# A change to a kernel

A Trainium2 kernel in raw Bass. Each change is traced through the code before it is run; then its result is given, and at the end why.

## The inputs

From the reference program:

~~~python
kernel_name = 'mk_macaron_d1_jaxref_r4_4761e6'
_drawn_inputs = setup_inputs
def setup_inputs(seed: int=0):
    np.random.seed(seed)
    _w = jnp.asarray
    def _L0_attn_setup():
        import jax, jax.numpy as jnp
        import numpy as np
        H = 256
        B_SZ = 4
        L = 512
        key = jax.random.key(seed)
        ks = jax.random.split(key, 7)
        s_in = 1.0 / np.sqrt(H)
        x = jax.random.normal(ks[0], (B_SZ, L, H), dtype=jnp.float32)
        W_proj = jax.random.uniform(ks[1], (4 * H, H), minval=-s_in, maxval=s_in, dtype=jnp.float32)
        W_delta = jax.random.uniform(ks[2], (H, H), minval=-s_in, maxval=s_in, dtype=jnp.float32)
        b_delta = jax.random.uniform(ks[3], (H,), minval=-s_in, maxval=s_in, dtype=jnp.float32)
        A = 0.02 * jax.random.normal(ks[4], (1, 1, H), dtype=jnp.float32)
        Bp = 0.02 * jax.random.normal(ks[5], (1, H, 1), dtype=jnp.float32)
        D = jnp.ones((1,), dtype=jnp.float32)
        return {'x': x, 'W_proj': W_proj, 'A': A, 'Bp': Bp, 'D': D, 'W_delta': W_delta, 'b_delta': b_delta}
    _L0_attn_in = _L0_attn_setup()
    def _L0_ffn_setup():
        import math
        import jax, jax.numpy as jnp
        import numpy as np
        CAPACITY_FACTOR = 1.25
        key = jax.random.key(seed)
        ks = jax.random.split(key, 5)
        B, S, H, F, E = (4, 1024, 256, 256, 32)
        scale_in = 1.0 / math.sqrt(H)
        scale_mid = 1.0 / math.sqrt(F)
        return {'x': jax.random.normal(ks[0], (B, S, H), dtype=jnp.float32), 'w_router': jax.random.normal(ks[1], (H, E), dtype=jnp.float32) * scale_in, 'w_gate': jax.random.normal(ks[2], (E, H, F), dtype=jnp.float32) * scale_in, 'w_up': jax.random.normal(ks[3], (E, H, F), dtype=jnp.float32) * scale_in, 'w_down': jax.random.normal(ks[4], (E, F, H), dtype=jnp.float32) * scale_mid}
    _L0_ffn_in = _L0_ffn_setup()
    _d = {'L0_attn_x': _L0_attn_in['x'], 'L0_attn_W_proj': _L0_attn_in['W_proj'], 'L0_attn_A': _L0_attn_in['A'], 'L0_attn_Bp': _L0_attn_in['Bp'], 'L0_attn_D': _L0_attn_in['D'], 'L0_attn_W_delta': _L0_attn_in['W_delta'], 'L0_attn_b_delta': _L0_attn_in['b_delta'], 'L0_ffn_w_router': _L0_ffn_in['w_router'], 'L0_ffn_w_gate': _L0_ffn_in['w_gate'], 'L0_ffn_w_up': _L0_ffn_in['w_up'], 'L0_ffn_w_down': _L0_ffn_in['w_down']}
    _x0 = _d['L0_attn_x']
    _d['L0_attn_x'] = jax.random.normal(jax.random.fold_in(jax.random.key(seed), 1), (8, 2048, 256), dtype=_x0.dtype)
    del _x0
    return _d
def setup_inputs(seed=0):
    import zlib
    import numpy as np
    out = dict(_drawn_inputs(seed))
    spreads = {}
    factors = {}
    for name, (base, spread) in spreads.items():
        noise = np.random.default_rng([zlib.crc32(name.encode()), seed]).standard_normal(out[name].shape)
        drawn = base * np.exp(spread * noise) if base else spread * noise
        out[name] = jnp.asarray(drawn.astype(out[name].dtype))
    for name, factor in factors.items():
        out[name] = (out[name] * factor).astype(out[name].dtype)
    return out
~~~

## The kernel

This version passes the check below. Parts that the changes do not touch are left out, as marked.

~~~python
from contextlib import ExitStack
import concourse.bass as bass
from concourse import mybir
ALU = mybir.AluOpType
ACT = mybir.ActivationFunctionType
AX = mybir.AxisListType.X
F32 = mybir.dt.float32
F32R = mybir.dt.float32r
BF16 = mybir.dt.bfloat16
U32 = mybir.dt.uint32
P = 128
H = 256
# ... lines 13 to 15 left out
BATCH, SEQ = 8, 2048
T = BATCH * SEQ
NT = T // P
TB = SEQ // P
# ... lines 20 to 23 left out
NC = TB // CH
NU = BATCH * NC
# ... lines 26 to 35 left out
def apart(eng):
    eng.sem_inc(PASSED[eng.engine], 1)
class Count:
    def __init__(self, sem, credit=0):
        self.sem, self.credit = sem, credit
    def at(self, n):
        assert n + self.credit >= 1
        return n + self.credit
    def grant(self, eng):
        eng.sem_inc(self.sem, self.credit)
class Links:
    def __init__(self, sem):
        self.sem, self.n = sem, 0
# ... lines 49 to 51 left out
def macaron(nc, x, w_proj0, w_delta_t, w_c, w_c_t, w_r_t, a_vec, b_vec, d_vec, b_delta,
            w_router, w_gate, w_up, w_down, c_f32, c_bf16, c_u32, out):
    with ExitStack() as ctx:
        names = [0]
        def sb(shape, dt=F32, stack=ctx, name="t"):
            names[0] += 1
            return stack.enter_context(nc.sbuf_tensor(f"{name}_{names[0]}", shape, dt))
        def sem(name):
            names[0] += 1
            return ctx.enter_context(nc.semaphore(f"{name}_{names[0]}"))
# ... lines 62 to 67 left out
        slots2 = nc.dram_tensor("slots2", [DROP, RW], F32, kind="Internal").ap()
        ps = ctx.enter_context(nc.psum_tensor("ps", [P, 8, 512], F32))
        NF = 128 + 32 + 8 + ET
        CF = sb([P, NF], name="cf")
        CB = sb([P, 256], BF16, name="cb")
        TOK = sb([P, NT], U32, name="tok")
        WR = sb([P, HC, E], name="wr")
        WA = sb([P, 8, H], F32R, name="wa")
        EMPTY = sb([P, E, ET], U32, name="empty")
        FR = 10
        NFILL = DROP // (P * FR)
        ZERO = sb([P, FR * RW], name="zero")
        zeroed = sem("zeroed")
        filled = [sem(f"filled{k}") for k in range(2)]
        IDENT = CF[:, 0:128]
        REV = CF[:, 128:160]
        NHALF = CF[:, 160:168]
        PLACE = CF[:, 168:168 + ET]
        LATER = CB[:, 0:128]
        ONES = CB[:, 128:256]
        def mid(ap, n):
# ... lines 89 to 94 stand in the diff
            loaded = [sem(f"x_in{k}") for k in range(4 * XR)]
            stored = [sem(f"x_out{k}") for k in range(4 * XR)]
            def __init__(self, turn, src, dst):
                self.first = turn * NQ4
                self.src = src.rearrange("(q j p) d -> q p j d", p=P, j=4)
                self.dst = dst.rearrange("(q j p) d -> q p j d", p=P, j=4)
            def pair(self, n):
                b = (n + 2 * self.first) // NC % XR
                return self.X[:, b, CH * n % TB:CH * n % TB + CH, :]
            def tile(self, k):
                return self.X[:, (k + 4 * self.first) // TB % XR, k % TB, :]
            def quarter(self, q):
                return self.X[:, (q + self.first) // 4 % XR, 4 * (q % 4):4 * (q % 4) + 4, :]
            def load(self, sp, q):
                use, slot = divmod(q + self.first, self.SLOTS)
                if use:
                    sp.wait_ge(self.stored[slot], 16 * use)
                sp.dma_start(self.quarter(q), self.src[q]).then_inc(self.loaded[slot], 16)
            def arrived(self, eng, q):
                use, slot = divmod(q + self.first, self.SLOTS)
                eng.wait_ge(self.loaded[slot], 16 * (use + 1))
# ... lines 116 to 122 left out
        class Tail:
            def __init__(self, stack, tag, rows_ring, own, turn_banks, logit_banks, count_bank, raw_bank, spare_bank, groups, stream, slots):
                self.bt, self.bl, self.bc, self.br = turn_banks, logit_banks, count_bank, raw_bank
                self.banks = [spare_bank if lo else logit_banks[t % len(logit_banks)] for t, lo, hi in CHOICES]
                self.groups, self.stream, self.slots, self.xr = groups, stream, slots, rows_ring
                self.own = own
                self.group_of = [g for g, (lo, hi) in enumerate(groups) for _ in range(lo, hi)]
# ... lines 130 to 133 left out
                self.rb, self.nb, self.ve, self.mn = (s([P, RR, TB]) for _ in range(4))
                self.s1, self.s2 = s([P, RR, TB]), s([P, RR, TB])
                self.xn = s([P, rows_ring, TB, RW], F32, "xn")
                self.xt = s([P, 2, HC, 2 * CH, P])
                self.lt = s([P, 2, P])
                self.d = s([P, TB, E])
                self.cand = s([P, TB, E])
                self.oh = s([P, 2, E * (TB + 1)], BF16)
                self.sums = s([P, 2, E * (TB + 1)], BF16)
                self.small = s([P, 2, 9, TB])
                self.slot = s([P, rows_ring, TB], U32)
                self.stats_in = count(f"{tag}_bn")
# ... lines 146 to 155 left out
                self.evac = count(f"{tag}_evac", 3)
# ... lines 157 to 168 left out
                self.scattered = [sem(f"{tag}_scattered{k}") for k in range(rows_ring)]
# ... lines 170 to 178 left out
            def dve_stats(self, dve, n):
# ... lines 180 to 183 left out
                ins.then_inc(self.stats_in.sem, 1)
            def dve_aggr(self, dve, g):
                lo, hi = self.groups[g]
                dve.wait_ge(self.rdone.sem, self.rdone.at(g - 1))
                dve.wait_ge(self.stats_in.sem, self.stats_in.at(hi))
# ... lines 189 to 194 left out
            def pool_rstd(self, pool, g):
                lo, hi = self.groups[g]
                t, r, n = lo // NC, lo // NC % RR, CH * (hi - lo)
                k = slice(CH * lo % TB, CH * lo % TB + n)
                if lo % NC == 0:
                    pool.wait_ge(self.ready.sem, self.ready.at(min(t - 3, BATCH - 2)))
# ... lines 201 to 221 left out
            def dve_moments(self, dve, g):
                lo, hi = self.groups[g]
                r, n = lo // NC % RR, CH * (hi - lo)
                k = slice(CH * lo % TB, CH * lo % TB + n)
                if self.own and g - 2 < self.own:
                    dve.wait_ge(self.rdone.sem, self.rdone.at(g - 1))
                dve.wait_ge(self.stats_in.sem, self.stats_in.at(hi))
# ... lines 229 to 236 left out
            def act_rstd(self, act, g):
                lo, hi = self.groups[g]
                t, r, n = lo // NC, lo // NC % RR, CH * (hi - lo)
                k = slice(CH * lo % TB, CH * lo % TB + n)
                if lo % NC == 0:
                    act.wait_ge(self.ready.sem, self.ready.at(min(t - 3, BATCH - 2)))
# ... lines 243 to 249 left out
            def dve_factors(self, dve, g):
                lo, hi = self.groups[g]
                t, r, n = lo // NC, lo // NC % RR, CH * (hi - lo)
                k = slice(CH * lo % TB, CH * lo % TB + n)
# ... lines 254 to 264 left out
                dve.wait_ge(self.rdone.sem, self.rdone.at(g + 1))
                dve.tensor_scalar(self.s2[:, r, k], self.nb[:, r, k], 0.5, None,
                                  ALU.mult).then_inc(self.scaled.sem, 1)
            def pool_base(self, pool, n):
                t = n // NC
                pool.wait_ge(self.normed.sem, self.normed.at(n + 1))
                pool.wait_ge(self.scaled.sem, self.scaled.at(self.group_of[n] + 1))
                apart(pool)
                for j in range(CH):
                    k = CH * n % TB + j
                    x_t = self.stream.tile(CH * n + j)
                    ins = nc.gpsimd.tensor_scalar(x_t, x_t, self.s1[:, t % RR, k:k + 1], self.s2[:, t % RR, k:k + 1],
                                                  ALU.mult, ALU.add)
                ins.then_inc(self.based.sem, 1)
            def pool_scatter(self, pool, c, u, bound):
                t, lo, hi = CHOICES[c]
                tiles = (lo + 2 * u, lo + 2 * u + 1)
                pool.wait_ge(self.ready.sem, self.ready.at(c + 1))
                apart(pool)
                for k in tiles:
                    nc.gpsimd.indirect_dma_start(
                        out=self.slots, out_offset=bass.IndirectOffsetOnAxis(ap=self.slot[:, t % self.xr, k:k + 1], axis=0),
                        in_=self.xn[:, t % self.xr, k, :], in_offset=None, bounds_check=bound, oob_is_err=False,
                    ).then_inc(self.scattered[t % self.xr], 16)
            def all_scattered(self, sp):
                for k in range(self.xr):
                    sp.wait_ge(self.scattered[k], 16 * TB * len(range(k, BATCH, self.xr)))
            def act_setup(self, act):
                self.evac.grant(act)
                self.kept.grant(act)
                self.normed.grant(act)
            def act_norm(self, act, n):
                t = n // NC
                if n % NC == 0 and t >= self.xr:
                    act.wait_ge(self.scattered[t % self.xr], 16 * TB * (t // self.xr))
                act.wait_ge(self.rdone.sem, self.rdone.at(self.group_of[n] + 1))
                apart(act)
                for j in range(CH):
                    k = CH * n % TB + j
                    ins = act.activation(self.xn[:, t % self.xr, k, 0:H], self.stream.tile(CH * n + j), ACT.Identity,
                                         bias=self.nb[:, t % RR, k:k + 1], scale=self.rb[:, t % RR, k:k + 1])
                ins.then_inc(self.normed.sem, 1)
            def act_evac(self, act, n):
                p, o = n // 2, n % 2 * CH
                act.wait_ge(self.turned.sem, self.turned.at(n + 1))
                act.wait_ge(self.raw.sem, self.raw.at(p - 1))
                act.copy(self.xt[:, p % 2, :, o:o + CH, :],
                         ps[:, self.bt[n % len(self.bt)], :].rearrange("p (a b c) -> p a b c", a=HC, b=CH)
                         ).then_inc(self.evac.sem, 1)
            def act_keep(self, act, p):
                act.wait_ge(self.raw.sem, self.raw.at(p + 1))
                act.wait_ge(self.logits.sem, self.logits.at(p - 1))
                act.copy(self.lt[:, p % 2, :], ps[:, self.br, 0:P]).then_inc(self.kept.sem, 1)
            def act_base(self, act, n):
# ... lines 319 to 324 left out
                for j in range(CH):
                    k = CH * n % TB + j
# ... lines 327 to 337 left out
            def pe_turn(self, pe, n):
                pe.wait_ge(self.normed.sem, self.normed.at(n + 1))
                pe.wait_ge(self.evac.sem, self.evac.at(n + 1 - len(self.bt)))
                for j in range(CH):
                    for h in range(HC):
                        o = (h * CH + j) * P
                        ins = pe.transpose(ps[:, self.bt[n % len(self.bt)], o:o + P],
                                           self.xn[:, n // NC % self.xr, CH * n % TB + j, h * P:(h + 1) * P], IDENT)
                ins.then_inc(self.turned.sem, 1)
            def pe_raw(self, pe, p):
                pe.wait_ge(self.evac.sem, self.evac.at(2 * p + 2))
                pe.wait_ge(self.kept.sem, self.kept.at(p))
                for h in range(HC):
                    for i in range(2 * CH):
                        ins = pe.matmul(ps[E * i:E * i + E, self.br, 0:P], WR[:, h, :], self.xt[:, p % 2, h, i, :],
                                        start=(h == 0), stop=(h == HC - 1))
                ins.then_inc(self.raw.sem, 1)
            def pe_logits(self, pe, p):
# ... lines 356 to 362 left out
                pe.transpose(ps[:, self.banks[c], o:o + P], self.lt[:, p % 2, :], IDENT).then_inc(self.logits.sem, 1)
            def pe_count(self, pe, c):
# ... lines 365 to 368 left out
                ct = ps[:, self.bc, 0:n * E].rearrange("p (e t) -> p e t", t=n)
                pe.matmul(ct, ONES, self.rows(self.sums, c)[:, :, 1:], start=True, stop=False, skip_group_check=True)
                pe.matmul(ct, LATER, self.rows(self.oh, c)[:, :, 1:], start=False, stop=True,
                          skip_group_check=True).then_inc(self.cnt.sem, 1)
            def pe_total(self, pe):
# ... lines 374 to 376 left out
                pe.matmul(ps[:, self.bc, 0:E], ONES, self.rows(self.sums, c)[:, :, CHOICES[c][2] - CHOICES[c][1]], start=True,
                          stop=True).then_inc(self.total, 1)
            def dve_empty(self, dve):
# ... lines 380 to 382 left out
                dve.tensor_tensor(free, mid(PLACE, E), last(ps[:, self.bc, 0:E], ET), ALU.is_ge).then_inc(links.sem, 1)
# ... lines 384 to 387 left out
            def post(self, dve, c, step):
# ... lines 389 to 394 left out
                lg = ps[:, self.banks[c], :].rearrange("p (t e) -> p t e", e=E)[:, tiles]
                ct = ps[:, self.bc, 0:n * E].rearrange("p (e t) -> p e t", t=n)
                mx, rr, se, gt, ci, acc, t1, t2, std = (s[:, k, 0:n] for k in range(9))
                row = self.xn[:, t % self.xr, tiles]
# ... lines 399 to 418 left out
                if step == 3:
                    dve.tensor_tensor(std, self.ve[:, t % RR, tiles], self.rb[:, t % RR, tiles], ALU.mult)
                    dve.tensor_scalar(row[:, :, R_B], self.mn[:, t % RR, tiles], -1.0, None, ALU.mult)
                    dve.tensor_copy(row[:, :, R_ID].bitcast(U32), TOK[:, TB * t + lo:TB * t + hi])
                if step == 4:
                    dve.wait_ge(self.expd.sem, self.expd.at(c + 1))
                    dve.reduce_sum(se, d, AX).then_inc(links.sem, 1)
                    dve.wait_ge(links.sem, links.next())
                    dve.tensor_scalar(row[:, :, R_A], std, 0.5, None, ALU.add)
                    dve.reciprocal(gt, se).then_inc(links.sem, 1)
                    dve.wait_ge(links.sem, links.next())
                if step == 5:
                    dve.wait_ge(self.cnt.sem, self.cnt.at(c + 1))
                    dve.tensor_tensor(counted, oh[:, :, 1:], ct, ALU.mult).then_inc(self.cread.sem, 1)
                    dve.wait_ge(self.cread.sem, self.cread.at(c + 1))
                    dve.reduce_sum(ci, counted.rearrange("p e t -> p t e"), AX).then_inc(links.sem, 1)
                    dve.wait_ge(links.sem, links.next())
                if step == 6:
                    dve.tensor_scalar(acc, ci, float(CAP), None, ALU.is_le)
                    dve.scalar_tensor_tensor(t1, rr, float(-CAP), ci, ALU.mult, ALU.add).then_inc(links.sem, 1)
                    dve.wait_ge(links.sem, links.next())
                    dve.scalar_tensor_tensor(t2, t1, float(DROP - 1 - BIG), acc, ALU.add, ALU.mult).then_inc(links.sem, 1)
                    dve.scalar_tensor_tensor(row[:, :, R_G], gt, 0.5, acc, ALU.mult, ALU.mult)
                    dve.wait_ge(links.sem, links.next())
# ... lines 443 to 448 stand in the diff
        WC, WCT = sb([P, HC, H], name="wc"), sb([P, HC, H], name="wct")
        VEC = sb([P, 6, HC], name="vec")
        s_att = sem("p3_w_in")
        ET_ROWS = "(e k p) d -> e p k d"
        GR = 3
        XG = sb([P, GR, ET, RW], name="xg")
        xg_in = [sem(f"e_xg_in{r}") for r in range(GR)]
        xg_first = sem("e_xg_first_tiles")
        def first_rows(sp, slots, e):
            rows = slots.rearrange(ET_ROWS, p=P, k=ET)
            sp.dma_start(XG[:, e % GR, 0:2], rows[e % E, :, 0:2]).then_inc(xg_first, 16)
            sp.dma_start(XG[:, e % GR, 2:ET], rows[e % E, :, 2:ET]).then_inc(xg_in[e % GR], 16)
            sp.dma_start(XG[:, (e + 1) % GR], rows[(e + 1) % E]).then_inc(xg_in[(e + 1) % GR], 16)
        def first_weights(sp, e):
            for k, v in enumerate(w_views):
                sp.dma_start(WRAW[:, 2 * k:2 * k + 2, :], v[e % E]).then_inc(w_in, 16)
        def fill(sp, k, slots, n):
            rows = slots.rearrange("(n p k) d -> n p (k d)", p=P, k=FR)
            sp.dma_start(rows[n], ZERO[:]).then_inc(filled[k], 16)
        CHOICES = ([(t, 0, TB) for t in range(BATCH - 2)] + [(BATCH - 2, 0, TB // 2), (BATCH - 2, TB // 2, TB)]
                   + [(BATCH - 1, 0, TB // 2), (BATCH - 1, TB // 2, 3 * TB // 4), (BATCH - 1, 3 * TB // 4, TB)])
        FRESH = {n: sb([P, E * (n + 1)], BF16, name="fresh") for n in sorted({hi - lo for t, lo, hi in CHOICES})}
        s_fresh = sem("fresh")
        def choices(S, at):
            return [c for c, (t, lo, hi) in enumerate(CHOICES) if NC * t + at - (TB - hi) // CH == S]
        def choice_of(n):
            return next(c for c, (t, lo, hi) in enumerate(CHOICES) if NC * t + lo // CH <= n < NC * t + hi // CH)
        def batches(S, at):
            return [t for t in range(BATCH) if NC * t + at == S]
        def route():
            with ExitStack() as st:
                stream = Stream(0, x, x1_rows)
                groups = []
                for t in range(BATCH):
                    w = 2 if t in (0, BATCH - 1) else 4
# ... lines 484 to 486 left out
                PARTS = [(0, 1, 3, 4) if t < BATCH - 1 else (0, 1, 2, 3) for t, lo, hi in CHOICES]
# ... lines 488 to 490 left out
                def put(S, lag):
                    return [n for n in (S - lag, S - lag - GAP) if 0 <= n < NU and place(n) + lag == S]
# ... lines 493 to 503 left out
                def _(sp):
# ... lines 505 to 509 left out
                    sp.dma_start(CB[:], c_bf16).then_inc(s_const, 16)
# ... lines 511 to 515 left out
                    sp.wait_ge(zeroed, 1)
                    stream.load(sp, 4)
                    stream.load(sp, 5)
                    for n in range(NFILL):
                        fill(sp, 0, slots1, n)
                        if n % 3 != 1 and 6 + n * 2 // 3 < 4 * XR:
                            stream.load(sp, 6 + n * 2 // 3)
                    for q in range(NQ4):
                        stream.store(sp, q, tail.based)
                        if q >= 2 and q - 2 + 4 * XR < NQ4:
                            stream.load(sp, q - 2 + 4 * XR)
                    for dst, src in ((WC, w_c), (WCT, w_c_t)):
                        sp.dma_start(dst[:], src.rearrange("(a p) e -> p a e", p=P)).then_inc(s_att, 16)
                    for k, v in enumerate((a_vec, b_vec, b_delta)):
                        sp.dma_start(VEC[:, k, :], v).then_inc(s_att, 16)
                    first_weights(sp, 0)
                    stream.all_stored(sp)
                    tail.all_scattered(sp)
                    first_rows(sp, slots1, 0)
                @block.gpsimd
                def _(pool):
                    nc.gpsimd.memset(ZERO[:], 0.0).then_inc(zeroed, 1)
# ... lines 538 to 543 stand in the diff
                                t, lo, hi = CHOICES[c]
                                if 2 * u < hi - lo:
# ... lines 546 to 551 stand in the diff
                    tail.based.grant(act)
                    nc.scalar.preload_act_table_set("natural_log_exp_and_others")
                    for S in range(-2, NU + GAP + 22):
                        for g, (lo, hi) in enumerate(groups):
                            if place(lo) + max(-3, 1 - lead[g]) == S:
                                tail.act_rstd(act, g)
                        for c in chosen(S, POST + 2):
                            tail.act_exp(act, c)
                        for n in put(S, 0):
                            tail.act_norm(act, n)
                        for n in put(S, 2):
                            tail.act_evac(act, n)
                        for n in put(S, 6):
                            if n % 2 == 0:
                                tail.act_keep(act, n // 2)
                        for n in put(S, BASE):
                            tail.act_base(act, n)
                @block.vector
                def _(dve):
                    for n, mask in FRESH.items():
                        dve.memset(mask[:], 1.0).then_inc(s_fresh, 1)
# ... lines 573 to 578 left out
                    for S in range(-2, NU + GAP + 22):
# ... lines 580 to 593 left out
                        if S == 5:
                            dve.wait_ge(s_const, 64)
                            dve.wait_ge(s_prep, 1)
                            dve.tensor_copy(WT[:], ps[:, 7, :].rearrange("p (a b) -> p a b", a=2)).then_inc(s_prepd, 1)
# ... lines 598 to 607 left out
                    tail.dve_empty(dve)
                @block.tensor
                def _(pe):
                    pe.wait_ge(s_const, 64)
                    tail.pe_setup(pe)
                    for S in range(NU + GAP + 22):
                        if S == 4:
                            pe.wait_ge(s_w, 64)
                            for kh in range(HC):
                                for j in range(HC):
                                    ins = pe.matmul(ps[:, 7, kh * H:(kh + 1) * H], WIN[:, j, kh * P:(kh + 1) * P],
                                                    WIN[:, 2 + j, :], start=(j == 0), stop=(j == HC - 1))
                            ins.then_inc(s_prep, 1)
                        for c in chosen(S, POST + 2):
                            tail.pe_count(pe, c)
                        for n in put(S, 0):
                            tail.pe_turn(pe, n)
                        for n in put(S, 4):
                            if n % 2 == 0:
                                tail.pe_raw(pe, n // 2)
                        for n in put(S, 7):
# ... lines 629 to 634 stand in the diff
        whi = count("e_whi")
        wlo = count("e_wlo", 1)
        masked = count("e_id_masked")
        oidx = count("e_oidx")
        based = count("e_base")
        turned = count("e_turned")
        xhi = count("e_xhi")
        xlo = count("e_xlo", 2)
        gu = count("e_gu", 4)
        silu = count("e_silu")
        hm = count("e_h", 2)
        hhi = count("e_hhi")
        hlo = count("e_hlo", 2)
        yd = count("e_y", 2 * NQ)
        ysum = count("e_ysum", 2)
        def experts(turn, slots, rows):
            with ExitStack() as st:
                first, end = turn * E, turn * E + E
                WS = sb([P, 2, 2, 6, F], F32R, st, "ws")
                XS = sb([P, 2, HC, CAP], F32R, st, "xs")
                SG = sb([P, 2, SL], F32, st, "sg")
# ... lines 656 to 663 left out
                def _(sp):
# ... lines 665 to 690 left out
                def _(pool):
# ... lines 692 to 707 left out
                def _(act):
# ... lines 709 to 713 left out
                    def x_hi(e, q):
# ... lines 715 to 717 left out
                        o = ps[:, q % 2, :].rearrange("p (a b) -> p a b", a=HC)[:, :, 0:widths[q]]
# ... lines 719 to 743 left out
                    for e in range(first, end):
                        more = e + 1 < end
                        for m in range(4):
                            act.wait_ge(gu.sem, gu.at(4 * e + m + 1))
                            act.wait_ge(hm.sem, hm.at(4 * e + m - 1))
                            act.activation(SG[:, m % 2, :], ps[:, 2 + 2 * (m % 2), 0:SL],
# ... lines 750 to 760 left out
                def _(dve):
# ... lines 762 to 769 left out
                    def x_lo(e, q):
                        dve.wait_ge(xhi.sem, xhi.at(NQ * e + q + 1))
                        o = ps[:, q % 2, :].rearrange("p (a b) -> p a b", a=HC)[:, :, 0:widths[q]]
# ... lines 773 to 793 left out
                    def y_sum(e, q):
# ... lines 795 to 798 left out
                        for j in range(widths[q] // P):
                            k = 2 * q + j
                            ins = dve.scalar_tensor_tensor(
                                YS[:, e % YR, k, :], ps[:, 6 + (NQ * e + q) % 2, j * H:(j + 1) * H],
# ... lines 803 to 809 left out
                    for e in range(first, end):
                        more = e + 1 < end
                        for m in range(4):
                            dve.wait_ge(silu.sem, silu.at(4 * e + m + 1))
                            dve.wait_ge(hlo.sem, hlo.at(4 * e + m - 1))
                            dve.tensor_tensor(HF[:, m % 2, :], ps[:, 3 + 2 * (m % 2), 0:SL], SG[:, m % 2, :],
# ... lines 816 to 833 left out
                def _(pe):
                    if turn == 0:
                        for c in (gu, yd):
                            c.grant(pe)
                    def turn_in(e, quads):
                        if e == first:
                            pe.wait_ge(xg_first, 16 * (turn + 1))
                        elif quads[0] == 0:
                            pe.wait_ge(xg_in[e % GR], 16 * (e // GR + 1))
                        for q in quads:
                            if e == first and q == 1:
                                pe.wait_ge(xg_in[e % GR], 16 * (e // GR + 1))
                            pe.wait_ge(xlo.sem, xlo.at(NQ * e + q - 1))
                            if q == 1:
                                pe.wait_ge(xlo.sem, xlo.at(NQ * e))
                            for j in range(widths[q] // P):
                                for h in range(HC):
                                    o = h * 2 * P + j * P
                                    ins = pe.transpose(ps[:, q % 2, o:o + P],
                                                       XG[:, e % GR, 2 * q + j, h * P:(h + 1) * P], IDENT)
                            ins.then_inc(turned.sem, 1)
                    def product(dst, left, right):
                        terms = [(a, b, k) for k in range(HC) for a, b in ((0, 0), (0, 1), (1, 0))]
# ... lines 857 to 862 stand in the diff
                        r = e % 2
                        pe.wait_ge(wlo.sem, wlo.at(3 * e + 2))
                        for m in range(4):
                            c, f = divmod(m, 2)
                            pe.wait_ge(xlo.sem, xlo.at(NQ * e + (2, NQ)[c]))
                            pe.wait_ge(hm.sem, hm.at(4 * e + m - 1))
                            for n in range(2):
                                ins = product(
                                    ps[:, 2 + 2 * (m % 2) + n, 0:SL],
                                    lambda a, k: WS[:, r, a, 2 * n + k, f * P:(f + 1) * P],
                                    lambda b, k: XS[:, b, k, SL * c:SL * c + SL],
                                )
                            ins.then_inc(gu.sem, 1)
                        if more:
                            turn_in(e + 1, range(2))
                        pe.wait_ge(wlo.sem, wlo.at(3 * e + 3))
                        for q in range(NQ):
                            if q == 2 and more:
                                turn_in(e + 1, range(2, NQ))
                            pe.wait_ge(hlo.sem, hlo.at(4 * e + 2 * (2 * P * q + widths[q] > SL) + 2))
                            pe.wait_ge(ysum.sem, ysum.at(NQ * e + q - 1))
                            for j in range(widths[q] // P):
                                ins = product(
                                    ps[:, 6 + (NQ * e + q) % 2, j * H:(j + 1) * H],
# ... lines 887 to 890 left out
        def attention():
            with ExitStack() as st:
                BG, BX, BY, BC = 0, 1, 3, 7
# ... lines 894 to 899 left out
                RA, NA, VEA, MNA = (s([P, 2, TB]) for _ in range(4))
                BSA, MVA = s([P, 2, 4, 6]), s([P, 2, 4, 2])
                XA = s([P, TB, H + 1])
# ... lines 903 to 911 left out
                stats_in = count("a_bn")
# ... lines 913 to 937 left out
                SPREAD = [t < BATCH - 3 for t, lo, hi in CHOICES]
                POST_AT = [(15, 16, 17, 19, 20, 20, 21) if wide else (15, 16, 16, 17, 17, 19, 19) if t < BATCH - 2
                           else (15, 16, 16, 17, 17, 17, 17) for wide, (t, lo, hi) in zip(SPREAD, CHOICES)]
                COUNT_AT = [19 if t < BATCH - 2 else 17 for t, lo, hi in CHOICES]
# ... lines 942 to 945 left out
                FIRST, LAST = A_STATS, NU + 20
                def at(S, lag):
                    return [S - lag] if 0 <= S - lag < NU else []
                @block.sync
                def _(sp):
# ... lines 951 to 960 left out
                @block.gpsimd
                def _(pool):
                    tail.pool_setup(pool)
                    tail.based.grant(pool)
                    bound = pool.to_reg(DROP - 1)
                    rstd.grant(pool)
                    def a_rstd(p):
                        a, r = p // 4, p // 4 % 2
                        if p % 4 == 0:
                            pool.wait_ge(normed.sem, normed.at(NC * (a - 1)))
                        pool.wait_ge(stats.sem, stats.at(p + 1))
                        apart(pool)
                        k = slice(4 * (p % 4), 4 * (p % 4) + 4)
                        nc.gpsimd.tensor_scalar(VEA[:, r, k], MVA[:, p % 2, :, 1], EPS, None, ALU.add)
                        nc.gpsimd.tensor_scalar(MNA[:, r, k], MVA[:, p % 2, :, 0], -1.0, None,
                                                ALU.mult).then_inc(a_links.sem, 1)
                        pool.wait_ge(a_links.sem, a_links.next())
                        apart(pool)
                        nc.gpsimd.tensor_tensor(RA[:, r, k], VEA[:, r, k], NHALF[:, 0:4],
                                                ALU.pow).then_inc(a_links.sem, 1)
                        pool.wait_ge(a_links.sem, a_links.next())
# ... lines 982 to 987 stand in the diff
                                a_rstd(n // 2)
                        for u in reversed(range(NC)):
# ... lines 990 to 995 stand in the diff
                        for n in at(S, RES + 1):
                            if n % 2 == 1 and n // 2 < tail.own:
                                tail.pool_rstd(pool, n // 2)
                @block.scalar
                def _(act):
                    tail.act_setup(act)
                    normed.grant(act)
                    da_done.grant(act)
                    nc.scalar.preload_act_table_set("natural_log_exp_and_others")
                    act.wait_ge(s_att, 80)
                    act.wait_ge(s_set, 2)
                    def a_norm(n):
                        a, c = n // NC, n % NC
                        if a >= 1:
                            act.wait_ge(b_turned.sem, b_turned.at(n - NC + 1))
                        act.wait_ge(rstd.sem, rstd.at(n // 2 + 1))
                        apart(act)
                        for j in range(CH):
                            k = CH * c + j
                            ins = act.activation(XA[:, k, 0:H], stream.tile(CH * n + j), ACT.Identity,
                                                 bias=NA[:, a % 2, k:k + 1], scale=RA[:, a % 2, k:k + 1])
                        ins.then_inc(normed.sem, 1)
                    def x_hi(n):
                        act.wait_ge(b_turned.sem, b_turned.at(n + 1))
                        act.wait_ge(residual_done.sem, residual_done.at(n - 2))
                        act.copy(XS[:, n % 3, 0].rearrange("p a b -> p (a b)"), ps[:, BX, :]).then_inc(x_hi_done.sem, 1)
                    def softplus(n):
# ... lines 1023 to 1025 left out
                        for h in range(HC):
                            ins = act.activation(AB[:, n % 2, h, :], ps[:, BZ[n % 2], h * CT:(h + 1) * CT], ACT.Abs,
# ... lines 1028 to 1061 left out
                    for n in range(NU - NC, NU):
                        tail.act_base(act, n)
                @block.vector
                def _(dve):
# ... lines 1066 to 1073 left out
                    def a_stats(p):
# ... lines 1075 to 1077 left out
                        ins.then_inc(stats_in.sem, 1)
                    def a_aggr(p):
                        dve.wait_ge(rstd.sem, rstd.at(p - 1))
                        dve.wait_ge(stats_in.sem, stats_in.at(p + 1))
# ... lines 1082 to 1085 left out
                    def a_sums(a):
                        dve.wait_ge(gram_done.sem, gram_done.at(NC * a + NC))
                        dve.tensor_copy(GS[:], ps[:, BG, 0:NG]).then_inc(gram_read.sem, 1)
                    def a_factors(a):
                        dve.wait_ge(sums_done.sem, sums_done.at(a + 1))
                        dve.wait_ge(residual_done.sem, residual_done.at(NC * (a - 1)) if a >= 1 else 1)
                        sums = ps[:, BC, :]
# ... lines 1093 to 1111 left out
                    def x_lo(n):
                        dve.wait_ge(x_hi_done.sem, x_hi_done.at(n + 1))
                        dve.tensor_tensor(XS[:, n % 3, 1].rearrange("p a b -> p (a b)"), ps[:, BX, :],
                                          XS[:, n % 3, 0].bitcast(F32).rearrange("p a b -> p (a b)"),
                                          ALU.subtract).then_inc(x_lo_done.sem, 1)
                    def softplus(n):
                        dve.wait_ge(log_done.sem, log_done.at(n + 1))
                        for h in range(HC):
                            ins = dve.scalar_tensor_tensor(AB[:, n % 2, h, :], ps[:, BZ[n % 2], h * CT:(h + 1) * CT],
# ... lines 1121 to 1131 left out
                    def x_new(n):
                        dve.wait_ge(residual_done.sem, residual_done.at(n + 1))
                        x_t = stream.pair(n).rearrange("p a b -> p (a b)")
                        dve.tensor_tensor(x_t, x_t, ps[:, BY, :], ALU.add).then_inc(x_added.sem, 1)
# ... lines 1136 to 1157 left out
                            if n % 2 == 0:
                                a_stats(n // 2)
                        for n in at(S, RES):
                            dve.wait_ge(x_added.sem, x_added.at(n + 1))
                            apart(dve)
                            tail.dve_stats(dve, n)
                        for n in at(S, A_STATS):
                            if n % 2 == 0:
                                a_aggr(n // 2)
                        for n in at(S, RES):
                            if n % 2 == 1:
                                if n // 2 < tail.own:
                                    tail.dve_aggr(dve, n // 2)
                                else:
                                    tail.dve_moments(dve, n // 2)
                        for part in (3, 4, 5, 6, 1, 2, 0):
                            chosen(S, part, False)
                        for part in (4, 6, 1, 2, 3, 0):
                            chosen(S, part, True)
                    tail.dve_empty(dve)
                @block.tensor
                def _(pe):
# ... lines 1180 to 1185 stand in the diff
                        if c == 0 and a >= 1:
                            pe.wait_ge(gram_read.sem, gram_read.at(a))
                        for j in range(CH):
                            x_c = XA[:, CH * c + j, :]
                            first = c == 0 and j == 0
                            end = c == NC - 1 and j == CH - 1
                            pe.matmul(ps[:, BG, 0:H + 1], x_c[:, 0:P], x_c, start=first, stop=end,
                                      skip_group_check=True)
                            ins = pe.matmul(ps[:, BG, H + 1:NG], x_c[:, P:H], x_c[:, P:H + 1], start=False, stop=end,
                                            skip_group_check=True)
                        ins.then_inc(gram_done.sem, 1)
                    def sums(a):
                        pe.wait_ge(gram_read.sem, gram_read.at(a + 1))
                        if a >= 1:
                            pe.wait_ge(tail.kept.sem, tail.kept.at(4 * a - 3))
                        if a >= 3:
                            pe.wait_ge(tail.cread.sem, tail.cread.at(a - 2))
                        pe.transpose(ps[:, BC, 0:P], GS[:, P:H], IDENT)
                        for h in range(HC):
                            for k in range(HC):
                                ins = pe.matmul(ps[:, BC, P + h:P + h + 1], WCT[:, k, h * P:(h + 1) * P],
# ... lines 1207 to 1209 left out
                    def turn(n):
                        pe.wait_ge(normed.sem, normed.at(n + 1))
                        pe.wait_ge(x_lo_done.sem, x_lo_done.at(n))
                        for h in range(HC):
                            for j in range(CH):
                                o = h * CT + j * P
                                ins = pe.transpose(ps[:, BX, o:o + P], XA[:, CH * n % TB + j, h * P:(h + 1) * P], IDENT)
                        ins.then_inc(b_turned.sem, 1)
                    terms = [(a, b, k) for k in range(HC) for a, b in ((0, 0), (0, 1), (1, 0))]
                    def delta(n):
                        pe.wait_ge(x_lo_done.sem, x_lo_done.at(n + 1))
                        pe.wait_ge(softplus_done.sem, softplus_done.at(n - 1))
                        for h in range(HC):
                            for i, (a, b, k) in enumerate(terms):
                                ins = pe.matmul(ps[:, BZ[n % 2], h * CT:(h + 1) * CT],
# ... lines 1225 to 1227 left out
                    def residual(n):
# ... lines 1229 to 1234 left out
                        for j in range(CH):
                            for i, (a, b, k) in enumerate(terms):
                                pe.matmul(ps[:, BY, j * H:(j + 1) * H], XS[:, n % 3, a, k, j * P:(j + 1) * P],
                                          WA[:, 4 + 2 * b + k, :], start=(i == 0), stop=False, skip_group_check=True)
                            for i, src in enumerate((YT, CC)):
                                for h in range(HC):
                                    ins = pe.matmul(ps[:, BY, j * H + h * P:j * H + (h + 1) * P],
# ... lines 1242 to 1245 left out
                    def counts(S, wide):
                        for c in parts(S, COUNT_AT):
                            if SPREAD[c] == wide:
                                pe.wait_ge(sums_read.sem, sums_read.at(min(CHOICES[c][0] + 3, BATCH)))
                                pe.wait_ge(tail.kept.sem, tail.kept.at(min((S - LOGIT - 2) // 2 + 1, NU // 2)))
                                tail.pe_count(pe, c)
                    for S in range(FIRST, LAST):
                        counts(S, False)
                        for n in at(S, RES):
                            residual(n)
                        for n in at(S, TURN):
                            turn(n)
                        for a in batches(S, 1):
                            sums(a)
                        for n in at(S, DELTA):
                            delta(n)
                        counts(S, True)
                        for n in at(S, LOGIT + 1):
                            if n % 2 == 1:
                                tail.pe_logits(pe, n // 2)
                        for n in at(S, LOGIT):
                            if n % 2 == 1:
                                for a in batches(S, 2):
                                    pe.wait_ge(sums_read.sem, sums_read.at(a + 1))
                                for c in parts(S, [n + 1 for n in COUNT_AT]):
                                    pe.wait_ge(tail.cread.sem, tail.cread.at(c + 1))
                                tail.pe_raw(pe, n // 2)
                        for n in at(S, NORM):
                            tail.pe_turn(pe, n)
# ... lines 1275 to 1280 stand in the diff
        experts(1, slots2, out)
_ARRAYS = ["x", "w_proj0", "w_delta_t", "w_c", "w_c_t", "w_r_t", "a_vec", "b_vec", "d_vec", "b_delta",
           "w_router", "w_gate", "w_up", "w_down", "c_f32", "c_bf16", "c_u32"]
def kernel(L0_attn_x, L0_attn_W_proj, L0_attn_A, L0_attn_Bp, L0_attn_D, L0_attn_W_delta, L0_attn_b_delta,
           L0_ffn_w_router, L0_ffn_w_gate, L0_ffn_w_up, L0_ffn_w_down):
    import concourse.bacc as bacc
    import ml_dtypes
    import numpy as np
    from concourse.bass_utils import run_bass_kernel_spmd
    def c(a):
        return np.ascontiguousarray(a)
    def halves(v):
        return c(np.asarray(v).reshape(HC, P).T)
    w = np.asarray(L0_attn_W_proj)
    i, f = np.arange(P), np.float32
    c_f32 = np.concatenate([np.eye(P, dtype=f), np.tile((E - np.arange(E)).astype(f), (P, 1)),
                            np.full((P, 8), -0.5, f),
                            (i[:, None] + P * np.arange(ET)[None, :]).astype(f)], axis=1)
    c_bf16 = np.concatenate([-(i[:, None] > i[None, :]).astype(f), np.ones((P, P), f)],
                            axis=1).astype(ml_dtypes.bfloat16)
    c_u32 = c((i[:, None] + P * np.arange(NT)[None, :]).astype(np.uint32))
# ... lines 1302 to 1317 left out
    return r.results[0]["out"].reshape(BATCH, SEQ, H)
~~~

## The check

Each version is built for the chip and then run in the instruction-level simulator with its race detector on. The run must end, and the outputs must be finite and agree with the reference within bounds. A version can fail by a data race, a semaphore race, a deadlock, NaN or inf, wrong values, a read of memory that it has not written, or a refusal by the build. The simulator fills memory that was never written with NaN and refuses most reads of bytes that still belong to an earlier tile. The race detector takes semaphore waits and drains, with what follows from them, as order. Queue order serves between TensorE's matmuls and transposes, except in the row-tile case below; on another engine it does not order a compute instruction's write after an earlier compute instruction's read, whatever the distance. It also counts as data races, when nothing orders them, two engines on one PSUM bank and 32-partition quadrant, reads included; two matmuls from different row tiles of one tiling mode into one bank and quadrant; and two Pool instructions in which different Q7 cores both read or both write the same 16 partitions, the cores being counted from each operand's start partition. A wait on an engine's compute instruction covers its earlier compute instructions. Most reads of SBUF or PSUM bytes last written under another tensor's name are refused, padding included.

## Change 1, to the kernel above

~~~diff
--- before.py
+++ after.py
@@ -89,6 +89,9 @@
             return ap.unsqueeze(1).to_broadcast([P, n, ap.shape[1]])
         def last(ap, k):
             return ap.unsqueeze(2).to_broadcast([P, ap.shape[1], k])
+        def keep_awake(pe, bank, n):
+            for _ in range(n):
+                pe.matmul(ps[:, bank, 0:2 * P], ONES, CB[:], start=True, stop=True)
         class Stream:
             X = sb([P, XR, TB, H], F32, name="x")
             SLOTS = 4 * XR
@@ -443,6 +446,7 @@
                     dve.tensor_scalar(t1, t2, float(BIG), None, ALU.add).then_inc(links.sem, 1)
                     dve.wait_ge(links.sem, links.next())
                     dve.tensor_copy(self.slot[:, t % self.xr, tiles], t1).then_inc(self.ready.sem, 1)
+        nearly = sem("nearly_scattered")
         WRAW = sb([P, 6, F], name="wraw")
         w_views = [w.rearrange("e (a p) f -> e p a f", p=P) for w in (w_gate, w_up, w_down)]
         w_in = sem("e_w_in")
@@ -538,6 +542,7 @@
                     bound = pool.to_reg(DROP - 1)
                     pool.wait_ge(s_const, 64)
                     pool.wait_ge(filled[0], 16 * NFILL)
+                    issued = 0
                     for S in range(SCATTER, NU + GAP + SCATTER + NC):
                         for u in reversed(range(NC)):
                             for c in chosen(S, SCATTER + u):
@@ -546,6 +551,9 @@
                                     p = NC * t + lo // CH + u
                                     pool.wait_ge(tail.evac.sem, tail.evac.at(min(p + 18, NU)))
                                     tail.pool_scatter(pool, c, u, bound)
+                                    issued += 1
+                                    if issued == NU - 2:
+                                        pool.sem_inc(nearly, 1)
                 @block.scalar
                 def _(act):
                     tail.act_setup(act)
@@ -629,6 +637,9 @@
                             if n % 2 == 0:
                                 tail.pe_logits(pe, n // 2)
                     tail.pe_total(pe)
+                    pe.wait_ge(tail.evac.sem, tail.evac.at(NU))
+                    pe.wait_ge(nearly, 1)
+                    keep_awake(pe, tail.bt[0], 30)
         NQ = (ET + 1) // 2
         YR = 3
         y_out = [sem(f"e_y_out{r}") for r in range(YR)]
@@ -857,6 +868,7 @@
                         for n, (a, b, k) in enumerate(terms):
                             ins = pe.matmul(dst, left(a, k), right(b, k), start=(n == 0), stop=(n == len(terms) - 1))
                         return ins
+                    keep_awake(pe, 7, 4)
                     turn_in(first, range(NQ))
                     for e in range(first, end):
                         more = e + 1 < end
@@ -982,6 +994,7 @@
                         apart(pool)
                         nc.gpsimd.tensor_tensor(NA[:, r, k], MNA[:, r, k], RA[:, r, k],
                                                 ALU.mult).then_inc(rstd.sem, 1)
+                    issued = 0
                     for S in range(FIRST, LAST + NC):
                         for n in at(S, A_STATS + 1):
                             if n % 2 == 0:
@@ -990,6 +1003,9 @@
                             for c in parts(S, pairs_at(u)):
                                 if 2 * u < CHOICES[c][2] - CHOICES[c][1]:
                                     tail.pool_scatter(pool, c, u, bound)
+                                    issued += 1
+                                    if issued == NU - 2:
+                                        pool.sem_inc(nearly, 1)
                         for n in at(S, BASE_AT):
                             if n < NU - NC:
                                 tail.pool_base(pool, n)
@@ -1180,6 +1196,8 @@
                     tail.pe_setup(pe)
                     residual_done.grant(pe)
                     pe.wait_ge(s_att, 80)
+                    pe.wait_ge(stats_in.sem, stats_in.at(1))
+                    keep_awake(pe, BX, 14)
                     def gram(n):
                         a, c = n // NC, n % NC
                         pe.wait_ge(normed.sem, normed.at(n + 1))
@@ -1275,6 +1293,9 @@
                         for n in at(S, GRAM):
                             gram(n)
                     tail.pe_total(pe)
+                    pe.wait_ge(tail.evac.sem, tail.evac.at(NU))
+                    pe.wait_ge(nearly, 2)
+                    keep_awake(pe, tail.bt[0], 30)
         route()
         experts(0, slots1, x1_rows)
         attention()
~~~

### Trace

1. The hunks, in order.
- `keep_awake(pe, bank, n)` issues n matmuls of `ONES` by `CB[:]` into `ps[:, bank, 0:256]`.
- `nearly` is a new semaphore, made in the outer scope.
- Route, Pool: a counter `issued`, and one `pool.sem_inc(nearly, 1)` at `NU - 2`.
- Route, PE tail: waits on `evac.at(NU)` and on `nearly` 1, then 30 matmuls into `tail.bt[0]`.
- Experts, PE start: four matmuls into bank 7, in both turns.
- Attention, Pool: the same counter, and the second increment of `nearly`.
- Attention, PE start: a wait on `stats_in.at(1)`, then 14 matmuls into `BX` (bank 1).
- Attention, PE tail: waits on `evac.at(NU)` and `nearly` 2, then 30 matmuls into that tail's `bt[0]`.

2. Is the new matmul legal? `ONES` is `CB[:, 128:256]`, bf16 [128, 128], and the moving operand is `CB` [128, 256] bf16. The output is 256 fp32 columns, 1 KiB of a 2 KiB bank, on all 128 partitions and a full array tile. PE reads SBUF and writes PSUM. `CB` is written by the `c_bf16` DMA, and route's PE begins with `pe.wait_ge(s_const, 64)`; the later phases use the same PE after it. `CB` is allocated in the outer stack, so its name holds. The values are finite sums of 0, -1 and 1.

3. Can the dummy products damage an accumulation? Each has `start=True`, which by the Trainium skill's PSUM page clears the written bits over the bank in the written quadrants. An open group in that bank would lose its sum. At the three sites no group is open: after `pe_total`, before the first `turn_in`, and before the first `gram`. Later users start afresh: `product` has `start=(n == 0)`, `turn` in `BX` is a transpose, and in route and attention nothing more is turned after n = 63. Stale bits do no harm there.

4. Does `issued` reach 62? The guard `2 * u < hi - lo` gives (hi - lo)/2 calls per choice. `tiles` holds two tiles, and `all_scattered` expects 16 per tile over all tiles, so there are 128/2 = 64 calls. `pair` and `mean` slices put `CH` at 2 (`xt` has 2·CH groups of E = 32 rows filling 128 partitions), so NC = 8 and NU = 64. The count passes 62 exactly once in each phase, and the variable is local to each engine function at the nesting where it is changed.

5. When is call 62 issued? For batch 7, the choice with hi = 12 comes two steps before the one with hi = 16 in route, each with u = 0, 1. Call 62 there is therefore the last of the choice (7, 8, 12). Nothing in it needs PE work placed after the new wait: `ready` comes from DVE's step 6, which needs `cnt`, and every `pe_count` lies in the loop before `pe_total`. The Pool waits on `evac` are at most `at(64)`, also fed by earlier `pe_turn` calls. In attention all scatters have the same producers, whatever order `pairs_at` gives. No cycle is formed by `nearly`.

6. Can `nearly` be met by the wrong increment? Both increments come from Pool in program order, route's first. The wait for 1 holds after the first, and the wait for 2 needs both. Nothing clears it. `sem_inc` on the sequencer does not show that the scatter ended, but no data rests on it; it only chooses when the filler starts.

7. Route tail, bank `bt[0]`. `act_evac` reads it and increments `evac` once per n. `evac` has credit 3, so `at(64)` is 67: the three granted and all 64 copies. With ScalarE's copies finished, turn-bank reads are closed by `pe.wait_ge(tail.evac.sem, tail.evac.at(NU))`. Could a logit or spare bank coincide with it? The bank arguments are left out. `pe_turn` keeps writing turn banks while DVE's `post` reads logits of earlier choices with no wait in `pe_turn` on DVE, so in the passing code a shared bank would collide; they must be separate.

8. Attention tail. The same wait is used on the second `Tail` object, granted by its own `act_setup`. Counts and raw share bank 7, as the `kept` and `cread` waits around `sums` suggest, and `BX`, `BY`, `BG` have readers of their own. The turn bank again has ScalarE as its only reader in the printed lines, so it closes likewise.

9. Attention start, bank 1. Does `stats_in.at(1)` arrive? The credit is zero, so the value is 1, given by `a_stats(0)` on DVE. That takes statistics of loaded rows; PE's `residual_done.grant(pe)` precedes the new wait, so even `a_factors` has its credit. Lines 1066 to 1077 are left out, but no printed DVE dependency before `a_stats(0)` lies after this PE wait. Inside the phase, `x_hi` waits on `b_turned`, which PE gives after these 14 matmuls, so ScalarE and DVE cannot be in bank 1.

10. Experts start, bank 7: what about `dve_empty`, which reads `ps[:, self.bc, 0:E]` after `pe_total`? In attention `bc` looks like bank 7. PE's chain `total`, `evac`, `nearly`, 30 matmuls does not include that DVE read, and `nearly` precedes the last choice's `post`. So order must come from the phase boundary. Each phase defines its engine functions in its own `@block`, and the block's exit is not printed.

11. Does other code show a boundary? `first_weights(sp, 0)` is issued before `all_scattered`, so `w_in` may be complete while route's `xn` is still being scattered. The phases take their large buffers from separate stacks, `xn` apparently in route's and `WS`, `XS` in `experts`, so space is reused, and ScalarE's first weight split has no printed wait on the scatters. That works if all engines meet at the block's end. The same meeting place orders `dve_empty` before the four matmuls, and experts 0's readers of bank 1 before attention. The filler at the end of route's and attention's blocks also fits engines idling until SP finishes. The Trainium skill does not say how a block closes, so this is an inference.

12. Weighing. Deadlock, accumulation and semaphore order close on printed lines. The riskiest access is `keep_awake(pe, 7, 4)` after attention, against `dve_empty`'s read of the count bank; the closing fact is the join between blocks, with `evac.at(NU)` closing the `bt[0]` writes. If that join were absent, a data race would come first. The forecast is a pass.

Verdict before the run: it passes the check (chance of passing: 77 in 100).

### Result

The version passed the check. It also gave the right result on a Trainium2 chip.

## Why change 1 passed

A near version failed with a semaphore race:

~~~text
SemaphoreRace: PE (I-3363) waits for semaphore $181 p1_scattered3_116 >= 464, which can be met by Pool (I-510) (incremented it to 272), Pool (I-511) (incremented it to 288), Pool (I-515) (incremented it to 304), Pool (I-516) (incremented it to 320), Pool (I-520) (incremented it to 336), Pool (I-521) (incremented it to 352), Pool (I-525) (incremented it to 368), Pool (I-526) (incremented it to 384), Pool (I-530) (incremented it to 400), Pool (I-531) (incremented it to 416), Pool (I-535) (incremented it to 432), Pool (I-536) (incremented it to 448), Pool (I-540) (incremented it to 464) and also by Pool (I-516) (incremented it to 320), Pool (I-520) (incremented it to 336), Pool (I-521) (increme [cut]
~~~

From that version to this one (the hunks that bear on the fault; 2 others are left out):

~~~diff
--- before.py
+++ after.py
@@ -290,7 +290,4 @@
                         in_=self.xn[:, t % self.xr, k, :], in_offset=None, bounds_check=bound, oob_is_err=False,
                     ).then_inc(self.scattered[t % self.xr], 16)
-            def nearly_scattered(self, pe, left):
-                k = (BATCH - 1) % self.xr
-                pe.wait_ge(self.scattered[k], 16 * (TB * len(range(k, BATCH, self.xr)) - left))
             def all_scattered(self, sp):
                 for k in range(self.xr):
@@ -450,4 +447,5 @@
                     dve.wait_ge(links.sem, links.next())
                     dve.tensor_copy(self.slot[:, t % self.xr, tiles], t1).then_inc(self.ready.sem, 1)
+        nearly = sem("nearly_scattered")
         WRAW = sb([P, 6, F], name="wraw")
         w_views = [w.rearrange("e (a p) f -> e p a f", p=P) for w in (w_gate, w_up, w_down)]
@@ -553,4 +552,7 @@
                                     pool.wait_ge(tail.evac.sem, tail.evac.at(min(p + 18, NU)))
                                     tail.pool_scatter(pool, c, u, bound)
+                                    issued += 1
+                                    if issued == NU - 2:
+                                        pool.sem_inc(nearly, 1)
                 @block.scalar
                 def _(act):
@@ -637,6 +639,6 @@
                     tail.pe_total(pe)
                     pe.wait_ge(tail.evac.sem, tail.evac.at(NU))
-                    tail.nearly_scattered(pe, 3)
-                    keep_awake(pe, tail.bt[0], 22)
+                    pe.wait_ge(nearly, 1)
+                    keep_awake(pe, tail.bt[0], 30)
         NQ = (ET + 1) // 2
         YR = 3
@@ -1001,4 +1004,7 @@
                                 if 2 * u < CHOICES[c][2] - CHOICES[c][1]:
                                     tail.pool_scatter(pool, c, u, bound)
+                                    issued += 1
+                                    if issued == NU - 2:
+                                        pool.sem_inc(nearly, 1)
                         for n in at(S, BASE_AT):
                             if n < NU - NC:
@@ -1289,6 +1295,6 @@
                     tail.pe_total(pe)
                     pe.wait_ge(tail.evac.sem, tail.evac.at(NU))
-                    tail.nearly_scattered(pe, 3)
-                    keep_awake(pe, tail.bt[0], 22)
+                    pe.wait_ge(nearly, 2)
+                    keep_awake(pe, tail.bt[0], 30)
         route()
         experts(0, slots1, x1_rows)
~~~

The PE tail has to start its filler when the scatters are almost done, and the pacing wait is where this change could break most easily. What keeps it right is `if issued == NU - 2:` followed by `pool.sem_inc(nearly, 1)`. Pool alone raises `nearly`, once per phase and in program order, so `pe.wait_ge(nearly, 1)` and `pe.wait_ge(nearly, 2)` each have one increment that can meet them.

The near version waited on the scatter DMAs' own semaphore. Its removed line asks for 16 × (16 × 2 − 3) = 464 of a total of 512. Scatters are in flight together, so several completion sets can reach 464. The message says this of `p1_scattered3_116 >= 464`: increments listed up to I-540 can meet it, and so can another set that starts at I-516.

The deciding rule is the checker's: where in-flight DMAs raise a semaphore by equal increments, as here, an increment that a wait did not count must be ordered after the wait or after the increments that the wait counted. The Trainium skill's DMA page supports it, since nothing orders DMAs across the 16 engines and a partial value does not tell which bytes have landed. `all_scattered` is safe because it waits for the full total.

Data rests on neither pacing wait. `pe.wait_ge(tail.evac.sem, tail.evac.at(NU))` stands in both versions and orders ScalarE's reads of the turn bank before the filler writes.

The trace in hindsight. The forecast was right. Step 6 decided it: both increments come from Pool in order, and no data rests on them.

Step 10 is false in "`nearly` precedes the last choice's `post`": no printed line orders the two. Pool may reach call 62 after DVE has finished that `post`.

Step 4 reaches the right `CH` on a wrong citation: no printed line has `mean` slices, and the groups of 32 rows are not in `xt`. They are the 2·CH outputs `ps[E * i:E * i + E, self.br, 0:P]` in `pe_raw`, which must fill the 128 partitions that `act_keep` reads, so CH = 2.

Recounted: 128/2 = 64 calls, the trigger at 62, and `evac.at(64)` = 67.

Steps 7 and 8 inferred bank separation from left-out arguments. Step 5's route order used the left-out `chosen`. Steps 10 and 11 rested on an unprinted block join. The checker's pass shows that these accesses are ordered in the program checked; the chip run gave the right result but does not prove the join.

To carry over. When an engine is paced by a partial count of a semaphore that several in-flight DMAs raise, check whether different completions can reach that count. An increment by the issuing engine at a fixed call removes the ambiguity, but shows only issue, not that data has landed.
